# A change to a kernel

A Trainium2 kernel in raw Bass. Each change is traced through the code before it is run; then its result is given, and at the end why.

## The inputs

The reference program's inputs, by name, type and shape:

~~~text
L0_attn_x: float32 [2, 1024, 128]
L0_attn_Wq: float32 [128, 128]
L0_attn_bq: float32 [128]
L0_attn_Wk: float32 [128, 128]
L0_attn_bk: float32 [128]
L0_attn_Wv: float32 [128, 128]
L0_attn_bv: float32 [128]
L0_attn_Wm: float32 [128, 128]
L0_attn_bm: float32 [128]
L0_ffn_Wg: float32 [16, 128]
L0_ffn_We_gate: float32 [16, 64, 128]
L0_ffn_We_up: float32 [16, 64, 128]
L0_ffn_We_down: float32 [16, 128, 64]
L0_ffn_Ws_gate: float32 [256, 128]
L0_ffn_Ws_up: float32 [256, 128]
L0_ffn_Ws_down: float32 [128, 256]
L0_ffn_Wsg: float32 [1, 128]
~~~

## The kernel

This version passes the check below. Parts that the changes do not touch are left out, as marked.

~~~python
import concourse.bass as bass
from concourse import mybir
from contextlib import ExitStack
F32 = mybir.dt.float32
F32R = mybir.dt.float32r
BF16 = mybir.dt.bfloat16
U32 = mybir.dt.uint32
ALU = mybir.AluOpType
ACT = mybir.ActivationFunctionType
AX = mybir.AxisListType
P = 128
D = 128
B, S = 2, 1024
T = B * S
NT = T // P
CH = 512
TC = CH // P
NCH = T // CH
E, MH, SH = 16, 64, 256
EH = E * MH + SH
NF = EH // P
NR = E + 1
H, HS = 16, 8
SCALE = HS ** -0.5
NQ = 4
HQ = H // NQ
TB = S // P
CB = S // CH
ROWS = 9 * HS
SHIFT = ROWS
VC = HS + 1
EPS = 1e-5
BIG = -1e30
HALF0 = [(0, h, i, 0) for i in range(TC) for h in range(HQ)]
HALF1 = [(1, h, i, p) for i in range(TC) for h in range(HQ) for p in range(2)]
OLD = 5
TURNS = HALF0[:OLD] + ["max1"] + HALF0[OLD:] + HALF1[:2] + ["max0"] + HALF1[2:]
NTURN = len(TURNS)
UNITS = [(cc, j) for cc in range(CB) for j in range(TC * (cc + 1))]
NU = len(UNITS)
NN = B * NQ
def unit_shape(cc, j):
    q0 = max(CH * cc, P * j)
    return q0, CH * (cc + 1) - q0, P * j >= CH * cc
def turn_no(N, k):
    if N == NN:
        return NN * NTURN - 1
    return N * NTURN + k - (1 if N or k > OLD else 0)
def turns_at():
    def cost(turn):
        half, h, i, piece = (0, 0, 0, 0) if isinstance(turn, str) else turn
        return 150 + (CH if half > piece else (i + 1) * P)
# ... lines 53 to 65 left out
TURNS_AT = turns_at()
EARLY = TURNS.index(HALF0[-1]) + 1
NPB = 3
G_BANK, U_BANKS, C_BANKS, Y_BANK, FRONT_BANK, SIDE_BANK = 0, (1, 2), (3, 4), 5, 6, 7
O_BANK, A_BANKS, ST_BANKS = 0, (1, 2, 3, 4), (5, 6, 7)
FRONT_BANK2 = 3
EARLY_KS = [k for k in range(EARLY) if k != OLD]
EARLY_TURNS = len(EARLY_KS)
def bank_of(a):
    return FRONT_BANK if a < EARLY_TURNS else A_BANKS[a % len(A_BANKS)]
def macaron(nc, x_in, w_gate, w_up, w_down, w_route, Wq, bq, Wk, bk, Wv, bv, Wm, bm, out):
    ctx = ExitStack()
    with ctx:
        def sb(name, shape, dt=F32):
            return ctx.enter_context(nc.sbuf_tensor(name, shape, dt))
        def sem(name):
            return ctx.enter_context(nc.semaphore(name))
# ... lines 83 to 149 left out
        qf = [v[:, 0:2 * CH].rearrange("p (s t) -> p s t", s=2) for v in spare]
        qr = [v[:, 2 * CH:4 * CH].rearrange("p (s t) -> p s t", s=2) for v in spare]
        qp = [v[:, 4 * CH:7 * CH].bitcast(BF16).rearrange("p (s a t) -> p s a t", s=2, a=3) for v in spare]
        ps = ctx.enter_context(nc.psum_tensor("ps", [P, 8, CH], F32))
        parts = nc.dram_tensor("parts", [B, CB, NQ, 2, 3, HS, HQ, CH], BF16, kind="Internal").ap()
# ... lines 155 to 170 left out
        vstep = sem("vstep")
        out_stored = sem("out_stored")
        FFN_SEMS = ("ve_ready", "pow_done", "xn_ready", "xT_psum", "xTh_ready", "xTl_ready", "lgT_psum", "lgT_ready",
# ... lines 174 to 182 left out
        qf_ready, part0_ready = sem("qf_ready"), sem("part0_ready")
        rest_ready = sem("rest_ready")
        part1_ready, part2_ready = sem("part1_ready"), sem("part2_ready")
        v_ready = sem("v_ready")
        parts_stored = sem("parts_stored")
# ... lines 188 to 191 left out
        o_ready = sem("o_ready")
        ot_psum, at_done = sem("ot_psum"), sem("at_done")
        atT_psum, atT_ready = sem("atT_psum"), sem("atT_ready")
        mo_psum, xa_added = sem("mo_psum"), sem("xa_added")
        blk = ctx.enter_context(nc.Block())
        def ge(eng, s, v):
            if v > 0:
                eng.wait_ge(s, v)
        def xs(c):
            return x[:, c * TC:(c + 1) * TC, :]
# ... lines 202 to 220 left out
            def store_parts(k):
                sp.wait_ge(part2_ready, k + 1)
                for n in range(NQ):
                    sp.dma_start(parts[k // CB, k % CB, n, :, :, :, :, :].rearrange("s a d h t -> (d h) (s a) t"),
                                 qp[k % 2][n * HQ * HS:(n + 1) * HQ * HS, :, :, :].rearrange("p s a t -> p (s a) t"))\
                        .then_inc(parts_stored, 16)
            def load_stack(b, n, chunks):
                for c in chunks:
                    def stacked(w, a0, a1):
                        return parts[b, c, n, w, a0:a1, :, :, :].rearrange("a d h t -> (a d) (h t)")
                    sp.dma_start(Ks[0:ROWS, n, c, :, :].rearrange("r h t -> r (h t)"),
                                 stacked(1, 0, 3).unsqueeze(0).broadcast_to([3, 3 * HS, HQ * CH])).then_inc(stack_loaded[n], 16)
                    for a in range(3):
                        sp.dma_start(Qs[a * 3 * HS:(a + 1) * 3 * HS, n, c, :, :].rearrange("r h t -> r (h t)"),
                                     stacked(0, a, a + 1).unsqueeze(0).broadcast_to([3, HS, HQ * CH])).then_inc(stack_loaded[n], 16)
                    if b and c == 0:
                        sp.dma_start(Qs[SHIFT:SHIFT + 2, n, :, :, :].rearrange("a c h t -> a (c h) t"),
                                     pads[0:2, 0, :].unsqueeze(1).broadcast_to([2, CB * HQ, CH])).then_inc(stack_loaded[n], 16)
            def load_shift(N, half):
                sp.wait_ge(a_done, (turn_no(N, TURNS.index("max0")) if half == 0 else turn_no(N + 1, OLD)) + 1)
                for part in range(2):
                    sp.dma_start(Qs[SHIFT + part:SHIFT + part + 1, N % NQ, half, :, :].rearrange("a h t -> a (h t)"),
                                 srow[:, half, part, :]).then_inc(shift_loaded[half], 16)
# ... lines 244 to 264 left out
                sp.wait_ge(ffn_sems[1]["y_added"], c + 1)
# ... lines 266 to 268 left out
        def _(pool):
            done = [0]
            def step(ins):
                done[0] += 1
                ins.then_inc(const_step, 1)
                pool.wait_ge(const_step, done[0])
            def inv_sqrt(k, ready, done, n):
                pool.wait_ge(ready, n + 1)
                pool.tensor_tensor(rstd[:, k, :], ve[:, k, :], neg_half[:], ALU.pow).then_inc(done, 1)
            def front(s, c):
                inv_sqrt(0, s["ve_ready"], s["pow_done"], c)
            def side(c):
                inv_sqrt(1, ve2_ready, pow2_done, c)
# ... lines 282 to 290 left out
            pool.memset(pads[:, 0, :], 0.0)
            pool.memset(pads[:, 1, :], 1.0).then_inc(pads_done, 1)
            step(pool.memset(sel[:], 0.0))
            routed = sel[:, 0:E * MH // P, :].rearrange("r f (s m) -> r f s m", m=MH)
            shared = sel[:, E * MH // P:NF, :]
            for part in range(3):
                pool.affine_select(out=routed, in_=routed, compare_op=ALU.not_equal, fill=1.0, base=-NR * part,
                                   pattern=[[-P // MH, E * MH // P], [-1, P // MH], [0, MH]], channel_multiplier=1)
                step(pool.affine_select(out=shared, in_=shared, compare_op=ALU.not_equal, fill=1.0,
                                        base=-NR * part - E, pattern=[[0, SH // P], [0, P]], channel_multiplier=1))
            pool.memset(ones_row[:], 1.0).then_inc(sel_done, 1)
            pool.wait_ge(high_parts, 4)
            pool.tensor_tensor(wdl[:], wd_in, wdh[:].bitcast(F32), ALU.subtract).then_inc(wdl_ready, 1)
            def low_h(s, g):
                if g < 0:
                    return
                pool.wait_ge(s["hh_ready"], g + 1)
                pool.tensor_tensor(hl[:, g % 2, :], hid_h[:, g % 2, :], hh[:, g % 2, :].bitcast(F32), ALU.subtract)\
                    .then_inc(s["hl_ready"], 1)
            for c in range(NCH):
                for f in range(NF):
                    low_h(s, c * NF + f - 2)
                    if f == 0 and c + 1 < NCH:
                        front(s, c + 1)
                    if c and f == 5:
                        side(c - 1)
                    if c == 0 and f == 3:
                        pool.memset(Vs[:], 1.0).then_inc(vpads_done, 1)
                    if c == 0 and f == 6:
                        step(pool.memset(mask[:], 0.0))
                        last = mask[:, CH - P:CH]
                        pool.affine_select(out=last, in_=last, compare_op=ALU.is_ge, fill=BIG, base=0,
                                           pattern=[[-1, P]], channel_multiplier=1).then_inc(mask_done, 1)
            low_h(s, NCH * NF - 2)
            low_h(s, NCH * NF - 1)
            side(NCH - 1)
            for U in range(NN * NU):
                cc, j = UNITS[U % NU]
                if unit_shape(cc, j)[2]:
                    pool.wait_ge(exp_done, (U + 1) * HQ)
                    v = pr[:, U % NPB, :, 0:P]
                    pool.affine_select(out=v, in_=v, compare_op=ALU.is_ge, fill=0.0, base=0,
# ... lines 333 to 344 left out
        def _(act):
            class Ffn:
                def __init__(self, s):
                    self.s = s
                def silu(self, c, f):
                    s, g = self.s, c * NF + f
                    act.wait_ge(s["g_psum"], g + 1)
                    ge(act, s["su_done"], g - 1)
                    act.activation(sg[:, f % 2, :], ps[:, G_BANK, :], ACT.Silu).then_inc(s["sg_ready"], 1)
                def evac_xT(self, c, bank=FRONT_BANK):
                    act.wait_ge(self.s["xT_psum"], c + 1)
                    act.activation(xTh[:, c % 2, :], ps[:, bank, :], ACT.Copy).then_inc(self.s["xTh_ready"], 1)
                def evac_lgT(self, c, bank=FRONT_BANK):
                    act.wait_ge(self.s["lgT_psum"], c + 1)
                    act.activation(lgT[:], ps[0:NR, bank, :], ACT.Copy).then_inc(self.s["lgT_ready"], 1)
                def tanh(self, c):
                    act.wait_ge(self.s["dz_ready"], c + 1)
                    act.activation(th[:], dz[:], ACT.Tanh, scale=0.5).then_inc(self.s["th_ready"], 1)
                def evac_cT(self, c, bank=FRONT_BANK):
                    act.wait_ge(self.s["cT_psum"], c + 1)
                    act.activation(cT[:, c % 2, :], ps[0:3 * NR, bank, 0:CH // 2].bitcast(BF16), ACT.Copy)\
                        .then_inc(self.s["cT_ready"], 1)
                def high_h(self, g):
                    if g < 0:
                        return
                    act.wait_ge(self.s["h_ready"], g + 1)
                    ge(act, self.s["h_used"], g - 1)
                    act.activation(hh[:, g % 2, :], hid_h[:, g % 2, :], ACT.Copy).then_inc(self.s["hh_ready"], 1)
                def evac_y(self, c):
                    act.wait_ge(self.s["h_used"], (c + 1) * NF)
                    ge(act, self.s["yb_psum"], c)
                    act.activation(yT, ps[:, Y_BANK, :], ACT.Copy).then_inc(self.s["yT_ready"], 1)
                def run(self, before):
                    for c in range(NCH):
                        for f in range(NF):
                            if c and f == 0:
                                self.evac_cT(c)
                            if c and f == 3:
                                self.evac_y(c - 1)
                            if c + 1 < NCH:
                                if f == 3:
                                    self.evac_xT(c + 1)
                                if f == 5:
                                    self.evac_lgT(c + 1)
                            before(c, f)
                            if c or f:
                                self.silu(c, f)
                            self.high_h(c * NF + f - 2)
                            if f == 7 and c + 1 < NCH:
                                self.tanh(c + 1)
                    self.high_h(NCH * NF - 2)
                    self.high_h(NCH * NF - 1)
                    self.evac_y(NCH - 1)
            def evac_xTa(k, bank=SIDE_BANK):
                act.wait_ge(xTa_psum, k + 1)
                ge(act, v_psum, k)
                act.activation(xTa[:], ps[:, bank, :], ACT.Copy).then_inc(xTa_ready, 1)
            def evac_qk(k, s):
                act.wait_ge(qk_psum, 2 * k + s + 1)
                ge(act, part2_ready, k)
                ge(act, parts_stored, k * NQ * 16)
                bias, scale = (bqs[:, 0:1], SCALE) if s == 0 else (bqk[:, 1:2], 1.0)
                act.activation(qf[k % 2][:, s, :], ps[:, SIDE_BANK, :], ACT.Identity, bias=bias, scale=scale).then_inc(qf_ready, 1)
                act.wait_ge(qf_ready, 2 * k + s + 1)
                act.activation(qp[k % 2][:, s, 0, :], qf[k % 2][:, s, :], ACT.Copy).then_inc(part0_ready, 1)
            def part1(k):
                act.wait_ge(rest_ready, k + 1)
                act.activation(qp[k % 2][:, :, 1, :], qr[k % 2], ACT.Copy).then_inc(part1_ready, 1)
            def side0(c, f):
                if f == 9 and c >= 1:
                    evac_xTa(c - 1)
                if c >= 2:
                    if f == 0:
                        evac_qk(c - 2, 0)
                    if f == 1:
                        evac_qk(c - 2, 1)
                    if f == 3:
                        part1(c - 2)
            def evac_o(K):
                N, cc = K // 2, K % 2
                act.wait_ge(pv_done, N * NU + (TC if cc == 0 else NU))
                if K == 0:
                    act.wait_ge(parts_stored, NCH * NQ * 16)
                act.activation(oT[:, N // NQ, N % NQ, cc * CH:(cc + 1) * CH], ps[:, O_BANK, :], ACT.Copy)\
                    .then_inc(o_ready, 1)
            def evac_atT(k, bank):
                act.wait_ge(atT_psum, k + 1)
                ge(act, mo_psum, k)
                act.activation(atT[:], ps[:, bank, :], ACT.Copy).then_inc(atT_ready, 1)
            def side1(c, f):
                if f == 7 and c < CB:
                    evac_atT(CB + c, SIDE_BANK)
            def high(w, src, loaded):
                act.wait_ge(loaded, 16)
                act.activation(w, src, ACT.Copy).then_inc(high_parts, 1)
# ... lines 440 to 449 left out
            act.wait_ge(attn_w_loaded, 8 * 16)
            act.mul(bqs[:], bqk[:, 0:1], SCALE).then_inc(bqs_ready, 1)
            act.wait_ge(bqs_ready, 1)
            first.run(side0)
            evac_qk(NCH - 2, 0)
            evac_qk(NCH - 2, 1)
            part1(NCH - 2)
            evac_xTa(NCH - 1, FRONT_BANK)
            evac_qk(NCH - 1, 0)
            evac_qk(NCH - 1, 1)
            part1(NCH - 1)
            second = Ffn(ffn_sems[1])
            for U in range(NN * NU):
                N, u = U // NU, U % NU
# ... lines 464 to 483 left out
            evac_o(2 * NN - 1)
            second.silu(0, 0)
            second.evac_cT(0, FRONT_BANK2)
            second.run(side1)
        @blk.tensor
        def _(pe):
            class Ffn:
                def __init__(self, s):
                    self.s = s
                def product(self, dst, high, low, c):
                    pe.matmul(dst, high, xTh[:, c % 2, :], start=True, stop=False)
                    pe.matmul(dst, high, xTl[:, c % 2, :], start=False, stop=False)
                    return pe.matmul(dst, low, xTh[:, c % 2, :], start=False, stop=True)
                def turn_x(self, c, bank=FRONT_BANK):
                    pe.wait_ge(self.s["xn_ready"], c + 1)
                    for t in range(TC):
                        ins = pe.transpose(ps[:, bank, t * P:(t + 1) * P], xn[:, 0, t, :], ident[:])
                    ins.then_inc(self.s["xT_psum"], 1)
                def logits(self, c, bank=FRONT_BANK):
                    pe.wait_ge(self.s["xTl_ready"], c + 1)
                    self.product(ps[0:NR, bank, :], wrh[:], wrl[:], c).then_inc(self.s["lgT_psum"], 1)
                def turn_logits(self, c, bank=FRONT_BANK):
                    pe.wait_ge(self.s["lgT_ready"], c + 1)
                    for t in range(TC):
                        ins = pe.transpose(ps[:, bank, t * NR:(t + 1) * NR], lgT[:, t * P:(t + 1) * P], ident[0:NR, 0:NR])
                    ins.then_inc(self.s["lg_psum"], 1)
                def turn_weights(self, c, bank=FRONT_BANK):
                    pe.wait_ge(self.s["cp_ready"], c + 1)
                    for t in range(TC):
                        ins = pe.transpose(ps[0:3 * NR, bank, 0:CH // 2].bitcast(BF16)[:, t * P:(t + 1) * P],
                                           cp[:, t, :, :].rearrange("p a r -> p (a r)"), identb[:])
                    ins.then_inc(self.s["cT_psum"], 1)
                def up(self, c, f):
                    s, g = self.s, c * NF + f
                    ge(pe, s["sg_ready"], g)
                    self.product(ps[:, G_BANK, :], wgh[:, f, :], wgl[:, f, :], c).then_inc(s["g_psum"], 1)
                    ge(pe, s["su_done"], g - 1)
                    self.product(ps[:, U_BANKS[f % 2], :], wuh[:, f, :], wul[:, f, :], c).then_inc(s["u_psum"], 1)
                def weights(self, c, f):
                    s, g = self.s, c * NF + f
                    if f == 0:
                        pe.wait_ge(s["cT_ready"], c + 1)
                    ge(pe, s["h_ready"], g - 1)
                    pe.matmul(ps[:, C_BANKS[f % 2], :], sel[:, f, :], cT[:, c % 2, :], start=True, stop=True)\
                        .then_inc(s["c_psum"], 1)
                def down(self, g):
                    if g < 0:
                        return
                    c, f = divmod(g, NF)
                    if g == 0:
                        pe.wait_ge(wdl_ready, 1)
                    pe.wait_ge(self.s["hh_ready"], g + 1)
                    if f == 0:
                        ge(pe, self.s["yT_ready"], c)
                    y, high = ps[:, Y_BANK, :], hh[:, f % 2, :]
                    pe.matmul(y, wdh[:, f, :], high, start=f == 0, stop=False)
                    pe.matmul(y, wdl[:, f, :], high, start=False, stop=False)
                    pe.wait_ge(self.s["hl_ready"], g + 1)
                    pe.matmul(y, wdh[:, f, :], hl[:, f % 2, :], start=False, stop=f == NF - 1).then_inc(self.s["h_used"], 1)
                def turn_y(self, c, bank=SIDE_BANK):
                    pe.wait_ge(self.s["yT_ready"], c + 1)
                    for t in range(TC):
                        ins = pe.transpose(ps[:, bank, t * P:(t + 1) * P], yT[:, t * P:(t + 1) * P], ident[:])
                    ins.then_inc(self.s["yb_psum"], 1)
                def run(self, early, after):
                    for c in range(NCH):
                        for f in range(NF):
                            early(c, f, 0)
                            if c or f:
                                self.up(c, f)
                            early(c, f, 1)
                            self.weights(c, f)
                            self.down(c * NF + f - 3)
                            if c + 1 < NCH:
                                if f == 2:
                                    self.turn_x(c + 1)
                                if f == 4:
                                    self.logits(c + 1)
                                if f == 5:
                                    self.turn_logits(c + 1)
                                if f == 9:
                                    self.turn_weights(c + 1)
                            after(c, f)
                    self.down(NCH * NF - 3)
                    self.down(NCH * NF - 2)
                    self.down(NCH * NF - 1)
            first, second = Ffn(ffn_sems[0]), Ffn(ffn_sems[1])
            def turn_xa(k, bank=SIDE_BANK):
                pe.wait_ge(xn2_ready, k + 1)
                for t in range(TC):
                    ins = pe.transpose(ps[:, bank, t * P:(t + 1) * P], xn[:, 1, t, :], ident[:])
                ins.then_inc(xTa_psum, 1)
            def project_qk(k, s):
                if s == 0:
                    pe.wait_ge(xTa_ready, k + 1)
                else:
                    pe.wait_ge(qf_ready, 2 * k + 1)
                pe.matmul(ps[:, SIDE_BANK, :], (wq, wk)[s][:], xTa[:], start=True, stop=True).then_inc(qk_psum, 1)
            def project_v(k):
                pe.wait_ge(qf_ready, 2 * k + 2)
                for t in range(TC):
                    ins = pe.matmul(ps[:, SIDE_BANK, t * P:(t + 1) * P], xTa[:, t * P:(t + 1) * P], wv[:],
                                    start=True, stop=True)
                ins.then_inc(v_psum, 1)
            def side0(c, f):
                if c >= 2:
                    if f == 0:
                        project_qk(c - 2, 1)
                    if f == 1:
                        project_v(c - 2)
                if c >= 1:
                    if f == 4:
                        ge(pe, v_ready, c - 1)
                        first.turn_y(c - 1)
                    if f == 8:
                        turn_xa(c - 1)
                    if f == 9:
                        project_qk(c - 1, 0)
            def a_turn(N, k):
                n, a = N % NQ, turn_no(N, k)
                if k == 0:
                    pe.wait_ge(stack_loaded[n], (4 if N == 0 else 8 if N < NQ else 17) * 16)
                    if N == 0:
                        pe.wait_ge(pads_loaded, 2 * 16)
                if N == 0 and k == EARLY:
                    pe.wait_ge(stack_loaded[0], 8 * 16)
                bank, turn = bank_of(a), TURNS[k]
                ge(pe, a_done, a if a < EARLY_TURNS else max(EARLY_TURNS, a - len(A_BANKS) + 1))
                if turn == "max0" or turn == "max1":
                    if turn == "max0":
                        half, M = 0, N
                        pe.wait_ge(a_done, turn_no(N, TURNS.index(HALF0[-1])) + 1)
                    else:
                        half, M = 1, N - 1
                        pe.wait_ge(max1_ready, M + 1)
                    pe.transpose(ps[0:HQ * TC, bank, 0:P],
                                 mmx[:, M % 2, half, :, :].rearrange("p h i -> p (h i)"), ident[:]).then_inc(a_psum, 1)
                    return
                half, h, i, piece = turn
                w = CH if half > piece else (i + 1) * P
                pe.matmul(ps[:, bank, 0:w], Qs[:, n, half, h, i * P:(i + 1) * P], Ks[:, n, piece, h, 0:w],
                          start=True, stop=True).then_inc(a_psum, 1)
            def early(c, f, half):
                if c == NCH - 1 and 2 * f < EARLY_TURNS:
                    if f == half == 0:
                        pe.wait_ge(first.s["cT_ready"], NCH)
                    a_turn(0, EARLY_KS[2 * f + half])
            def scores_t(U, h):
                N, (cc, j) = U // NU, UNITS[U % NU]
                n, i = N % NQ, U * HQ + h
                ge(pe, exp_done, i - 2)
                if h == 0 and j == 0:
                    pe.wait_ge(shift_loaded[cc], (N + 1) * 2 * 16)
                w = unit_shape(cc, j)[1]
                pe.matmul(ps[:, ST_BANKS[i % 3], 0:w],
                          Ks[:, n, j // TC, h, (j % TC) * P:(j % TC + 1) * P],
                          Qs[:, n, cc, h, CH - w:CH], start=True, stop=True).then_inc(st_psum, 1)
            def pv(U):
# ... lines 642 to 652 left out
                ins.then_inc(pv_done, 1)
            def turn_o(k, i, bank):
                for n in range(NQ):
                    t0 = (k % CB) * CH + i * P
                    ins = pe.transpose(ps[:, bank, n * P:(n + 1) * P], oT[:, k // CB, n, t0:t0 + P], ident[:])
                ins.then_inc(ot_psum, 1)
            def turn_at(k, bank):
                pe.wait_ge(at_done, (k + 1) * TC)
                for t in range(TC):
                    ins = pe.transpose(ps[:, bank, t * P:(t + 1) * P], at[:, t, :], ident[:])
                ins.then_inc(atT_psum, 1)
            def project_out(k, bank):
                pe.wait_ge(atT_ready, k + 1)
                for t in range(TC):
                    v = ps[:, bank, t * P:(t + 1) * P]
                    pe.matmul(v, atT[:, t * P:(t + 1) * P], wm[:], start=True, stop=False)
                    ins = pe.matmul(v, ones_row[:], bmr[:], start=False, stop=True)
                ins.then_inc(mo_psum, 1)
            def side1(c, f):
                k = CB + c
                if c < CB:
                    if f < TC:
                        if f == 0:
                            pe.wait_ge(o_ready, 2 * NN)
                            ge(pe, xa_added, k if c else 0)
                        else:
                            pe.wait_ge(at_done, k * TC + f)
                        turn_o(k, f, SIDE_BANK)
                    if f == 6:
                        ge(pe, second.s["y_added"], c)
                        turn_at(k, SIDE_BANK)
                    if f == 8:
                        project_out(k, SIDE_BANK)
                if c and f == 4:
                    if c < CB:
                        pe.wait_ge(at_done, (k + 1) * TC)
                    else:
                        pe.wait_ge(xa_added, NCH)
                    second.turn_y(c - 1)
            pe.wait_ge(ident_done, 1)
            first.turn_x(0)
            pe.wait_ge(wrl_ready, 1)
# ... lines 695 to 758 left out
        def _(dve):
            steps = [0]
            def step(ins):
                steps[0] += 1
                ins.then_inc(vstep, 1)
                dve.wait_ge(vstep, steps[0])
            def statistics(k, c, ready):
                for t in range(TC):
                    ins = dve.bn_stats(st[:, k, t, :], x[:, c * TC + t, :])
                step(ins)
                for t in range(TC):
                    ins = dve.bn_aggr(mv[:, k, t, :], st[:, k, t, :])
                step(ins)
                dve.tensor_scalar(ve[:, k, :], mv[:, k, :, 1], EPS, None, ALU.add).then_inc(ready, 1)
            def normalise_x(k, c, done, xn_ready):
                dve.wait_ge(done, c + 1)
                for t in range(TC):
                    ins = dve.tensor_scalar(xn[:, k, t, :], x[:, c * TC + t, :], mv[:, k, t, 0:1], rstd[:, k, t:t + 1],
                                            ALU.subtract, ALU.mult)
                ins.then_inc(xn_ready, 1)
            class Ffn:
                def __init__(self, s):
                    self.s = s
                def stats(self, c):
                    statistics(0, c, self.s["ve_ready"])
                def norm(self, c):
                    ge(dve, self.s["xT_psum"], c)
                    normalise_x(0, c, self.s["pow_done"], self.s["xn_ready"])
                def low_xT(self, c, bank=FRONT_BANK):
                    dve.wait_ge(self.s["xTh_ready"], c + 1)
                    dve.tensor_tensor(xTl[:, c % 2, :], ps[:, bank, :], xTh[:, c % 2, :].bitcast(F32), ALU.subtract)\
                        .then_inc(self.s["xTl_ready"], 1)
                def route(self, c, bank=FRONT_BANK):
                    s = self.s
                    dve.wait_ge(s["lg_psum"], c + 1)
                    dve.tensor_copy(lg[:], ps[:, bank, 0:TC * NR].rearrange("p (t r) -> p t r", r=NR)).then_inc(s["lg_read"], 1)
                    dve.wait_ge(s["lg_read"], c + 1)
                    for t in range(TC):
                        ins = dve.max(mx8[:, t, :], lg[:, t, 0:E])
                    step(ins)
                    dve.tensor_tensor(dz[:, 0, :], mx8[:, :, 1], mx8[:, :, 0], ALU.subtract)
                    dve.tensor_copy(dz[:, 1, :], lg[:, :, E]).then_inc(s["dz_ready"], 1)
                def experts(self, c):
                    for t in range(TC):
                        ins = dve.max_index(ix8[:, t, :], mx8[:, t, :], lg[:, t, 0:E])
                    step(ins)
                    step(dve.tensor_copy(ixf[:], ix8[:, :, 0:2]))
                    numbers = iota_e[:].unsqueeze(1).broadcast_to([P, TC, E])
                    dve.tensor_tensor(e1[:], numbers, ixf[:, :, 0:1].broadcast_to([P, TC, E]), ALU.is_equal)
                    step(dve.tensor_tensor(e2[:], numbers, ixf[:, :, 1:2].broadcast_to([P, TC, E]), ALU.is_equal))
                def weigh(self, c):
                    s = self.s
                    dve.wait_ge(s["th_ready"], c + 1)
                    step(dve.tensor_scalar(rw[:, 0:2, :], th[:], 1.0, 0.25, ALU.add, ALU.mult))
                    dve.tensor_copy(cf[:, :, E], rw[:, 1, :])
                    step(dve.tensor_scalar(rw[:, 2, :], rw[:, 0, :], -1.0, 0.5, ALU.mult, ALU.add))
                    dve.tensor_tensor(e1[:], e1[:], rw[:, 2, :].unsqueeze(2).broadcast_to([P, TC, E]), ALU.mult)
                    step(dve.tensor_tensor(e2[:], e2[:], rw[:, 0, :].unsqueeze(2).broadcast_to([P, TC, E]), ALU.mult))
                    step(dve.tensor_tensor(cf[:, :, 0:E], e1[:], e2[:], ALU.add))
                    ge(dve, s["cT_psum"], c)
                    step(dve.tensor_copy(cp[:, :, 0, :], cf[:]))
                    step(dve.tensor_tensor(cr[:], cf[:], cp[:, :, 0, :], ALU.subtract))
                    step(dve.tensor_copy(cp[:, :, 1, :], cr[:]))
                    dve.tensor_tensor(cp[:, :, 2, :], cr[:], cp[:, :, 1, :], ALU.subtract).then_inc(s["cp_ready"], 1)
                def times_u(self, g):
                    s, f = self.s, g % NF
                    dve.wait_ge(s["sg_ready"], g + 1)
                    dve.wait_ge(s["u_psum"], g + 1)
                    ge(dve, s["h_ready"], g - 2)
                    dve.tensor_tensor(su[:, g % 3, :], ps[:, U_BANKS[f % 2], :], sg[:, f % 2, :], ALU.mult).then_inc(s["su_done"], 1)
                def times_c(self, g):
                    if g < 0:
                        return
                    s, f = self.s, g % NF
                    dve.wait_ge(s["su_done"], g + 1)
                    dve.wait_ge(s["c_psum"], g + 1)
                    ge(dve, s["hl_ready"], g - 1)
                    dve.tensor_tensor(hid_h[:, f % 2, :], ps[:, C_BANKS[f % 2], :], su[:, g % 3, :], ALU.mult).then_inc(s["h_ready"], 1)
                def add_y(self, c, bank=SIDE_BANK):
                    dve.wait_ge(self.s["yb_psum"], c + 1)
                    dve.tensor_tensor(xs(c), ps[:, bank, :].rearrange("p (t d) -> p t d", d=D), xs(c), ALU.add)\
                        .then_inc(self.s["y_added"], 1)
                def run(self, early, after):
                    for c in range(NCH):
                        for f in range(NF):
                            early(c, f, 0)
                            self.times_u(c * NF + f)
                            if c and f == 5:
                                self.add_y(c - 1)
                            early(c, f, 1)
                            self.times_c(c * NF + f - 1)
                            if c + 1 < NCH:
                                if f == 0:
                                    self.stats(c + 1)
                                if f == 1:
                                    self.norm(c + 1)
                                if f == 3:
                                    self.low_xT(c + 1)
                                if f == 6:
                                    self.route(c + 1)
                                if f == 7:
                                    self.experts(c + 1)
                                if f == 8:
                                    self.weigh(c + 1)
                            after(c, f)
                    self.times_c(NCH * NF - 1)
            first, second = Ffn(ffn_sems[0]), Ffn(ffn_sems[1])
            def stats_a(k):
                dve.wait_ge(first.s["y_added"], k + 1)
                statistics(1, k, ve2_ready)
            def norm_a(k):
                ge(dve, xTa_psum, k)
                normalise_x(1, k, pow2_done, xn2_ready)
            def rest(k):
                dve.wait_ge(part0_ready, 2 * k + 2)
                dve.tensor_tensor(qr[k % 2], qf[k % 2], qp[k % 2][:, :, 0, :], ALU.subtract).then_inc(rest_ready, 1)
            def add_v(k):
                dve.wait_ge(v_psum, k + 1)
                j = (k % CB) * TC
                if k == 0:
                    dve.wait_ge(vpads_done, 1)
                dve.tensor_tensor(Vs[:, k // CB, j:j + TC, :, 0:HS],
                                  ps[:, SIDE_BANK, :].rearrange("p (t h d) -> p t h d", h=H, d=HS),
                                  bvb[:].rearrange("p (h d) -> p h d", d=HS).unsqueeze(1).broadcast_to([P, TC, H, HS]),
                                  ALU.add).then_inc(v_ready, 1)
            def part2(k):
                dve.wait_ge(part1_ready, k + 1)
                dve.tensor_tensor(qp[k % 2][:, :, 2, :], qr[k % 2], qp[k % 2][:, :, 1, :], ALU.subtract).then_inc(part2_ready, 1)
            def side0(c, f):
                if c >= 1:
                    if f == 5:
                        stats_a(c - 1)
                    if f == 7:
                        norm_a(c - 1)
                if c >= 2:
                    if f == 2:
                        rest(c - 2)
                    if f == 3:
                        add_v(c - 2)
                    if f == 4:
                        part2(c - 2)
            def early(c, f, half):
                if c == NCH - 1 and 2 * f < EARLY_TURNS:
                    a_turn(0, EARLY_KS[2 * f + half])
            def a_turn(N, k):
                a = turn_no(N, k)
                dve.wait_ge(a_psum, a + 1)
                bank, turn = bank_of(a), TURNS[k]
                if turn == "max0" or turn == "max1":
                    half = int(turn[3])
                    ge(dve, shift_loaded[half], (N - half) * 2 * 16)
                    step(dve.tensor_scalar(srow[:, half, 0, :], ps[0:HQ * TC, bank, 0:P], -1.0, None, ALU.mult))
                    dve.scalar_tensor_tensor(out=srow[:, half, 1, :], in0=ps[0:HQ * TC, bank, 0:P], scalar=-1.0,
                                             in1=srow[:, half, 0, :], op0=ALU.mult, op1=ALU.subtract).then_inc(a_done, 1)
                    return
                half, h, i, piece = turn
                dst = m2[:, N % 2, h, i, piece:piece + 1] if half else mmx[:, N % 2, 0, h, i:i + 1]
                if half > piece:
                    dve.reduce_max(dst, ps[:, bank, :], AX.X).then_inc(a_done, 1)
                else:
                    w = (i + 1) * P
                    dve.tensor_tensor_reduce(out=ps[:, bank, 0:w], in0=ps[:, bank, 0:w], in1=mask[:, CH - w:CH], scale=1.0,
                                             scalar=-3e38, op0=ALU.add, op1=ALU.max, accum_out=dst).then_inc(a_done, 1)
                if k == NTURN - 1:
                    dve.wait_ge(a_done, a + 1)
                    dve.tensor_tensor(mmx[:, N % 2, 1, :, :], m2[:, N % 2, :, :, 0], m2[:, N % 2, :, :, 1],
                                      ALU.max).then_inc(max1_ready, 1)
            def normalise(k, i, bank):
                dve.wait_ge(ot_psum, k * TC + i + 1)
                heads = ps[:, bank, :].rearrange("p (h v) -> p h v", v=32)
                step(dve.reciprocal(rec[:, i, :], heads[:, :, HS]))
                if i == 0:
                    ge(dve, atT_psum, k)
                dve.tensor_tensor(at[:, i, :].rearrange("p (h d) -> p h d", d=HS), heads[:, :, 0:HS],
                                  rec[:, i, :].unsqueeze(2).broadcast_to([P, H, HS]), ALU.mult).then_inc(at_done, 1)
            def add_out(k, bank):
                dve.wait_ge(mo_psum, k + 1)
                dve.tensor_tensor(xs(k), ps[:, bank, :].rearrange("p (t d) -> p t d", d=D), xs(k), ALU.add).then_inc(xa_added, 1)
            def side1(c, f):
                if c < CB:
                    if 1 <= f <= TC:
                        normalise(CB + c, f - 1, SIDE_BANK)
                    if f == 9:
                        add_out(CB + c, SIDE_BANK)
                        dve.wait_ge(xa_added, CB + c + 1)
            def low(n, w, src, high):
                dve.wait_ge(high_parts, n)
                dve.tensor_tensor(w, src, high.bitcast(F32), ALU.subtract).then_inc(low_parts, 1)
            dve.wait_ge(x_first_loaded, 16)
            first.stats(0)
            first.norm(0)
            dve.wait_ge(high_parts, 1)
            dve.tensor_tensor(wrl[:], wr_in, wrh[:].bitcast(F32), ALU.subtract).then_inc(wrl_ready, 1)
            first.low_xT(0)
            low(2, wgl[:], wg_in, wgh[:])
# ... lines 954 to 956 left out
            first.experts(0)
            first.weigh(0)
            dve.wait_ge(x_rest_loaded, 16)
            dve.wait_ge(attn_w_loaded, 8 * 16)
            first.run(early, side0)
            for k in range(EARLY, NTURN):
                a_turn(0, k)
                if k == EARLY + 3:
                    rest(NCH - 2)
                if k == EARLY + 4:
                    first.add_y(NCH - 1, FRONT_BANK)
                    stats_a(NCH - 1)
                if k == EARLY + 6:
                    part2(NCH - 2)
                if k == EARLY + 8:
                    norm_a(NCH - 1)
                if k == EARLY + 9:
                    add_v(NCH - 2)
                if k == EARLY + 20:
                    rest(NCH - 1)
                if k == EARLY + 22:
                    add_v(NCH - 1)
                if k == EARLY + 24:
                    part2(NCH - 1)
            for N in range(1, NN):
                for k in range(NTURN):
                    a_turn(N, k)
# ... lines 984 to 986 left out
            add_out(0, A_BANKS[1])
            dve.wait_ge(xa_added, 1)
            for i in range(TC):
                normalise(1, i, A_BANKS[i])
# ... lines 991 to 993 left out
            add_out(1, A_BANKS[1])
            dve.wait_ge(xa_added, 2)
            second.route(0, FRONT_BANK2)
            second.experts(0)
            second.weigh(0)
            second.run(lambda c, f, half: None, side1)
            second.add_y(NCH - 1)
_OUT = ("out_dram", (B, S, D))
def kernel(**inputs):
# ... lines 1003 to 1021 left out
    args = [nc.dram_tensor(n, v.shape, mybir.dt.from_np(v.dtype), kind="ExternalInput").ap() for n, v in arrays.items()]
    args.append(nc.dram_tensor(_OUT[0], (T, D), F32, kind="ExternalOutput").ap())
# ... lines 1024 to 1027 left out
~~~

## The check

Each version is built for the chip and then run in the instruction-level simulator with its race detector on. The run must end, and the outputs must be finite and agree with the reference within bounds. A version can fail by a data race, a semaphore race, a deadlock, NaN or inf, wrong values, a read of memory that it has not written, or a refusal by the build. The simulator fills memory that was never written with NaN and refuses most reads of bytes that still belong to an earlier tile.

## Change 1, to the kernel above

~~~diff
--- before.py
+++ after.py
@@ -71,6 +71,7 @@
 FRONT_BANK2 = 3
 EARLY_KS = [k for k in range(EARLY) if k != OLD]
 EARLY_TURNS = len(EARLY_KS)
+SECOND_Y = {(CB, 0): 0, (CB, 4): 1, (NCH - 1, 4): 2}
 def bank_of(a):
     return FRONT_BANK if a < EARLY_TURNS else A_BANKS[a % len(A_BANKS)]
 def macaron(nc, x_in, w_gate, w_up, w_down, w_route, Wq, bq, Wk, bk, Wv, bv, Wm, bm, out):
@@ -312,7 +313,7 @@
                     low_h(s, c * NF + f - 2)
                     if f == 0 and c + 1 < NCH:
                         front(s, c + 1)
-                    if c and f == 5:
+                    if c and f == 6:
                         side(c - 1)
                     if c == 0 and f == 3:
                         pool.memset(Vs[:], 1.0).then_inc(vpads_done, 1)
@@ -323,7 +324,17 @@
                                            pattern=[[-1, P]], channel_multiplier=1).then_inc(mask_done, 1)
             low_h(s, NCH * NF - 2)
             low_h(s, NCH * NF - 1)
+            def rest(k):
+                pool.wait_ge(part0_ready, 2 * k + 2)
+                pool.tensor_tensor(qr[k % 2], qf[k % 2], qp[k % 2][:, :, 0, :], ALU.subtract).then_inc(rest_ready, 1)
+            def part2(k):
+                pool.wait_ge(part1_ready, k + 1)
+                pool.tensor_tensor(qp[k % 2][:, :, 2, :], qr[k % 2], qp[k % 2][:, :, 1, :], ALU.subtract).then_inc(part2_ready, 1)
+            rest(NCH - 2)
             side(NCH - 1)
+            part2(NCH - 2)
+            rest(NCH - 1)
+            part2(NCH - 1)
             for U in range(NN * NU):
                 cc, j = UNITS[U % NU]
                 if unit_shape(cc, j)[2]:
@@ -374,11 +385,9 @@
                     act.wait_ge(self.s["h_used"], (c + 1) * NF)
                     ge(act, self.s["yb_psum"], c)
                     act.activation(yT, ps[:, Y_BANK, :], ACT.Copy).then_inc(self.s["yT_ready"], 1)
-                def run(self, before):
+                def run(self, before, after):
                     for c in range(NCH):
                         for f in range(NF):
-                            if c and f == 0:
-                                self.evac_cT(c)
                             if c and f == 3:
                                 self.evac_y(c - 1)
                             if c + 1 < NCH:
@@ -389,7 +398,10 @@
                             before(c, f)
                             if c or f:
                                 self.silu(c, f)
+                            if c and f == 0:
+                                self.evac_cT(c)
                             self.high_h(c * NF + f - 2)
+                            after(c, f)
                             if f == 7 and c + 1 < NCH:
                                 self.tanh(c + 1)
                     self.high_h(NCH * NF - 2)
@@ -401,11 +413,12 @@
                 act.activation(xTa[:], ps[:, bank, :], ACT.Copy).then_inc(xTa_ready, 1)
             def evac_qk(k, s):
                 act.wait_ge(qk_psum, 2 * k + s + 1)
-                ge(act, part2_ready, k)
-                ge(act, parts_stored, k * NQ * 16)
+                ge(act, part2_ready, k - 1)
                 bias, scale = (bqs[:, 0:1], SCALE) if s == 0 else (bqk[:, 1:2], 1.0)
                 act.activation(qf[k % 2][:, s, :], ps[:, SIDE_BANK, :], ACT.Identity, bias=bias, scale=scale).then_inc(qf_ready, 1)
+            def part0(k, s):
                 act.wait_ge(qf_ready, 2 * k + s + 1)
+                ge(act, parts_stored, (k - 1) * NQ * 16)
                 act.activation(qp[k % 2][:, s, 0, :], qf[k % 2][:, s, :], ACT.Copy).then_inc(part0_ready, 1)
             def part1(k):
                 act.wait_ge(rest_ready, k + 1)
@@ -418,6 +431,12 @@
                         evac_qk(c - 2, 0)
                     if f == 1:
                         evac_qk(c - 2, 1)
+            def side0_after(c, f):
+                if c >= 2:
+                    if f == 0:
+                        part0(c - 2, 0)
+                    if f == 1:
+                        part0(c - 2, 1)
                     if f == 3:
                         part1(c - 2)
             def evac_o(K):
@@ -450,13 +469,17 @@
             act.wait_ge(attn_w_loaded, 8 * 16)
             act.mul(bqs[:], bqk[:, 0:1], SCALE).then_inc(bqs_ready, 1)
             act.wait_ge(bqs_ready, 1)
-            first.run(side0)
+            first.run(side0, side0_after)
             evac_qk(NCH - 2, 0)
+            part0(NCH - 2, 0)
             evac_qk(NCH - 2, 1)
+            part0(NCH - 2, 1)
             part1(NCH - 2)
             evac_xTa(NCH - 1, FRONT_BANK)
             evac_qk(NCH - 1, 0)
+            part0(NCH - 1, 0)
             evac_qk(NCH - 1, 1)
+            part0(NCH - 1, 1)
             part1(NCH - 1)
             second = Ffn(ffn_sems[1])
             for U in range(NN * NU):
@@ -484,7 +507,7 @@
             evac_o(2 * NN - 1)
             second.silu(0, 0)
             second.evac_cT(0, FRONT_BANK2)
-            second.run(side1)
+            second.run(side1, lambda c, f: None)
         @blk.tensor
         def _(pe):
             class Ffn:
@@ -513,10 +536,11 @@
                         ins = pe.transpose(ps[0:3 * NR, bank, 0:CH // 2].bitcast(BF16)[:, t * P:(t + 1) * P],
                                            cp[:, t, :, :].rearrange("p a r -> p (a r)"), identb[:])
                     ins.then_inc(self.s["cT_psum"], 1)
-                def up(self, c, f):
+                def up(self, c, f, between=lambda: None):
                     s, g = self.s, c * NF + f
                     ge(pe, s["sg_ready"], g)
                     self.product(ps[:, G_BANK, :], wgh[:, f, :], wgl[:, f, :], c).then_inc(s["g_psum"], 1)
+                    between()
                     ge(pe, s["su_done"], g - 1)
                     self.product(ps[:, U_BANKS[f % 2], :], wuh[:, f, :], wul[:, f, :], c).then_inc(s["u_psum"], 1)
                 def weights(self, c, f):
@@ -549,7 +573,9 @@
                     for c in range(NCH):
                         for f in range(NF):
                             early(c, f, 0)
-                            if c or f:
+                            if c and f == 0:
+                                self.up(c, f, lambda: self.turn_weights(c))
+                            elif c or f:
                                 self.up(c, f)
                             early(c, f, 1)
                             self.weights(c, f)
@@ -561,8 +587,6 @@
                                     self.logits(c + 1)
                                 if f == 5:
                                     self.turn_logits(c + 1)
-                                if f == 9:
-                                    self.turn_weights(c + 1)
                             after(c, f)
                     self.down(NCH * NF - 3)
                     self.down(NCH * NF - 2)
@@ -624,10 +648,8 @@
                 pe.matmul(ps[:, bank, 0:w], Qs[:, n, half, h, i * P:(i + 1) * P], Ks[:, n, piece, h, 0:w],
                           start=True, stop=True).then_inc(a_psum, 1)
             def early(c, f, half):
-                if c == NCH - 1 and 2 * f < EARLY_TURNS:
-                    if f == half == 0:
-                        pe.wait_ge(first.s["cT_ready"], NCH)
-                    a_turn(0, EARLY_KS[2 * f + half])
+                if c == NCH - 1 and 1 <= f <= EARLY_TURNS // 2:
+                    a_turn(0, EARLY_KS[2 * (f - 1) + half])
             def scores_t(U, h):
                 N, (cc, j) = U // NU, UNITS[U % NU]
                 n, i = N % NQ, U * HQ + h
@@ -671,24 +693,23 @@
             def side1(c, f):
                 k = CB + c
                 if c < CB:
-                    if f < TC:
-                        if f == 0:
-                            pe.wait_ge(o_ready, 2 * NN)
-                            ge(pe, xa_added, k if c else 0)
-                        else:
-                            pe.wait_ge(at_done, k * TC + f)
-                        turn_o(k, f, SIDE_BANK)
+                    if f == 0:
+                        pe.wait_ge(o_ready, 2 * NN)
+                        ge(pe, xa_added, k if c else 0)
+                        turn_o(k, 0, SIDE_BANK)
+                        turn_o(k, 1, FRONT_BANK)
+                    if f in (2, 4):
+                        pe.wait_ge(at_done, k * TC + f // 2)
+                        turn_o(k, 1 + f // 2, SIDE_BANK)
                     if f == 6:
-                        ge(pe, second.s["y_added"], c)
                         turn_at(k, SIDE_BANK)
                     if f == 8:
                         project_out(k, SIDE_BANK)
-                if c and f == 4:
-                    if c < CB:
-                        pe.wait_ge(at_done, (k + 1) * TC)
-                    else:
+                if (c, f) in SECOND_Y:
+                    if c == CB:
                         pe.wait_ge(xa_added, NCH)
-                    second.turn_y(c - 1)
+                    ge(pe, second.s["y_added"], SECOND_Y[c, f])
+                    second.turn_y(SECOND_Y[c, f])
             pe.wait_ge(ident_done, 1)
             first.turn_x(0)
             pe.wait_ge(wrl_ready, 1)
@@ -843,15 +864,9 @@
                         for f in range(NF):
                             early(c, f, 0)
                             self.times_u(c * NF + f)
-                            if c and f == 5:
-                                self.add_y(c - 1)
                             early(c, f, 1)
                             self.times_c(c * NF + f - 1)
                             if c + 1 < NCH:
-                                if f == 0:
-                                    self.stats(c + 1)
-                                if f == 1:
-                                    self.norm(c + 1)
                                 if f == 3:
                                     self.low_xT(c + 1)
                                 if f == 6:
@@ -861,6 +876,10 @@
                                 if f == 8:
                                     self.weigh(c + 1)
                             after(c, f)
+                            if f == 1 and c + 1 < NCH:
+                                self.norm(c + 1)
+                            if f == 9 and c + 2 < NCH:
+                                self.stats(c + 2)
                     self.times_c(NCH * NF - 1)
             first, second = Ffn(ffn_sems[0]), Ffn(ffn_sems[1])
             def stats_a(k):
@@ -887,6 +906,7 @@
             def side0(c, f):
                 if c >= 1:
                     if f == 5:
+                        first.add_y(c - 1)
                         stats_a(c - 1)
                     if f == 7:
                         norm_a(c - 1)
@@ -898,8 +918,8 @@
                     if f == 4:
                         part2(c - 2)
             def early(c, f, half):
-                if c == NCH - 1 and 2 * f < EARLY_TURNS:
-                    a_turn(0, EARLY_KS[2 * f + half])
+                if c == NCH - 1 and 1 <= f <= EARLY_TURNS // 2:
+                    a_turn(0, EARLY_KS[2 * (f - 1) + half])
             def a_turn(N, k):
                 a = turn_no(N, k)
                 dve.wait_ge(a_psum, a + 1)
@@ -936,11 +956,16 @@
                 dve.tensor_tensor(xs(k), ps[:, bank, :].rearrange("p (t d) -> p t d", d=D), xs(k), ALU.add).then_inc(xa_added, 1)
             def side1(c, f):
                 if c < CB:
-                    if 1 <= f <= TC:
-                        normalise(CB + c, f - 1, SIDE_BANK)
+                    if f == 1:
+                        normalise(CB + c, 0, SIDE_BANK)
+                        normalise(CB + c, 1, FRONT_BANK)
+                    if f in (3, 5):
+                        normalise(CB + c, (f + 1) // 2, SIDE_BANK)
                     if f == 9:
                         add_out(CB + c, SIDE_BANK)
                         dve.wait_ge(xa_added, CB + c + 1)
+                if (c, f - 1) in SECOND_Y:
+                    second.add_y(SECOND_Y[c, f - 1])
             def low(n, w, src, high):
                 dve.wait_ge(high_parts, n)
                 dve.tensor_tensor(w, src, high.bitcast(F32), ALU.subtract).then_inc(low_parts, 1)
@@ -957,27 +982,19 @@
             first.experts(0)
             first.weigh(0)
             dve.wait_ge(x_rest_loaded, 16)
+            first.stats(1)
             dve.wait_ge(attn_w_loaded, 8 * 16)
             first.run(early, side0)
             for k in range(EARLY, NTURN):
                 a_turn(0, k)
-                if k == EARLY + 3:
-                    rest(NCH - 2)
                 if k == EARLY + 4:
                     first.add_y(NCH - 1, FRONT_BANK)
                     stats_a(NCH - 1)
-                if k == EARLY + 6:
-                    part2(NCH - 2)
                 if k == EARLY + 8:
                     norm_a(NCH - 1)
-                if k == EARLY + 9:
                     add_v(NCH - 2)
-                if k == EARLY + 20:
-                    rest(NCH - 1)
                 if k == EARLY + 22:
                     add_v(NCH - 1)
-                if k == EARLY + 24:
-                    part2(NCH - 1)
             for N in range(1, NN):
                 for k in range(NTURN):
                     a_turn(N, k)
@@ -995,6 +1012,7 @@
             dve.wait_ge(xa_added, 2)
             second.route(0, FRONT_BANK2)
             second.experts(0)
+            second.stats(1)
             second.weigh(0)
             second.run(lambda c, f, half: None, side1)
             second.add_y(NCH - 1)
~~~

### Trace

1. Hunks in order.
- `SECOND_Y` maps (2,0), (2,4), (3,4) to chunks 0, 1, 2.
- Pool: `side(c-1)` moves from f=5 to f=6, and `rest`/`part2` for k=2,3 come to Pool (qf, qr, qp; rest_ready, part2_ready).
- ACT: `evac_cT` goes after `silu`. `part0` is split from `evac_qk`, with waits part2_ready ≥ k-1 and parts_stored ≥ (k-1)*64.
- PE: `turn_weights(c)` moves into `up(c,0)` (bank 6). Early turns run at f=1..8.
- PE second pass: `turn_o` alternates over SIDE_BANK 7 and FRONT_BANK 6, and `turn_y` follows SECOND_Y.
- DVE: `stats` moves to f=9 for c+2, `norm` goes after `after`, and `add_y` moves into side0/side1. `normalise` runs at f=1 (twice), 3, 5, and the tail `rest`/`part2` are removed.

2. Sizes: EH=1280, NF=10, NCH=4, CB=2, TC=4. HALF0 has 16 entries, EARLY=17 and EARLY_TURNS=16. New early turns use index 2*(f-1)+half, which is 0..15 for f=1..8, so every early turn is issued once on PE and on DVE.

3. Is bank 6 free for early turn a=0, now that the cT wait is deleted? `weights(3,0)` executes `pe.wait_ge(s["cT_ready"], c + 1)`, i.e. 4, at f=0, before the turn at f=1. Closed.

4. Can `turn_weights` inside `up` block? PE issues the G product, then waits cp_ready c+1 from `weigh(c)` at DVE f=8 of c-1. ACT at f=0 runs `silu` (needs that G product), then `evac_cT` (needs cT_psum). PE then reaches `weights`. No cycle. `turn_x(c+1)` at f=2 overwrites bank 6 only after the cT_ready wait.

5. Pool `rest(2)`: part0_ready ≥ 6 comes from ACT's `part0(2,1)`. Could Pool's part2_ready increment stand in for DVE's `part2(1)`? Pool has first passed `low_h` for g=39, which needs hh_ready 40, hence h_ready 40, which DVE increments after its side0 work at c=3. Ordered. The operands are SBUF fp32/bf16 and the Pool op is an elementwise subtract, with no PSUM. `side(3)` follows `rest(2)`, whose inputs do not depend on `norm_a(3)`, so no loop forms.

6. qf slot: `evac_qk(2)` overwrites slot 0 after part2_ready 1, meaning `part2(0)` finished. `evac_qk(3)` waits 2. qp: `part0(2)` waits parts_stored 64 and `part0(3)` waits 128. Could a later store's increments fill that count? The SP order lines are partly left out. In the old code, `part2(1)` on DVE followed a turn needing stack chunk 0, and `part2(2)` followed turn EARLY, needing stack_loaded[0] ≥ 8*16. SP must therefore have loaded those chunks, hence waited for their stores, before storing the next chunk. No fault is shown.

7. Statistics: the first pass has `stats(1)` before the run, then `stats(2)` at c=0 f=9 and `stats(3)` at c=1 f=9. Each follows `norm` of the previous chunk, which has waited pow_done, so ve is free; mv is rewritten only behind the `step` wait in `statistics`, and rstd only behind Pool's wait for ve_ready. In the second pass, `stats(2)` at c=0 f=9 follows `add_out(2)` and `dve.wait_ge(xa_added, CB + c + 1)` = 3. For c=1 the value is 4. Closed.

8. Second-pass y: `evac_y(1)` at c=2 f=3 waits yb_psum 1, given by `turn_y(0)` at c=2 f=0. `evac_y(2)` at c=3 f=3 waits 2, given at c=2 f=4. The final one waits 3, given at c=3 f=4. No deadlock. What yT is a view of is left out, so whether its longer life meets another buffer cannot be judged.

9. Second-pass `turn_o`, c=0, k=2; at_done starts at 8. At f=0 PE writes i=0 to bank 7 and i=1 to bank 6. For c=1, bank 6 was released by the cT_ready wait in `weights(1,0)`. DVE at f=1 runs `normalise` 0 and 1, so at_done reaches 9, then 10. `turn_x(c+1)` into bank 6 waits xn_ready, which `norm` raises after both. Closed for bank 6.

10. Bank 7: at f=2 PE executes `pe.wait_ge(at_done, k * TC + f // 2)` = 9, and `normalise(2,0)` has then read bank 7. It writes i=2. DVE at f=3 runs `normalise(2,2,SIDE_BANK)`, raising at_done to 11. At f=4 PE waits at_done ≥ 8+2 = 10 and writes i=3 to bank 7. Value 10 was already reached at f=1 by the bank 6 block. The reader of the i=2 data only signals 11.

11. Does another PE wait at f=4 cover that read? `up(0,4)`: sg_ready 4 is ACT's silu through f=3, and su_done 3 is DVE `times_u` at f=2. `weights`: h_ready 3 is `times_c` of f=2, issued at DVE f=3 before `after`. `down(1)`: hh_ready 2 and hl_ready 2 are earlier still. `logits(1)`: xTl_ready 2 comes from `low_xT(1)` at DVE f=3, also before `after(0,3)`. `turn_y` is not called at c=0. Every one precedes `normalise(2,2)`, whose reciprocal and multiply both read bank 7. Nothing orders PE's transposes after those reads.

12. The same holds for c=1, k=3: the wait is 14 while 15 is needed. The Trainium skill's PSUM page says a TensorE write and a VectorE read in one bank and quadrant must be kept apart by semaphore. The hardware neither stalls nor arbitrates.

13. Remaining: `turn_at` at f=6 waits at_done (k+1)*TC = 12, which covers the last reader. `turn_y(0)` at c=2 f=0 waits xa_added 4. `turn_y(1)` at f=4 waits y_added 1 and `turn_y(2)` waits 2. All closed.

14. Forecast: the earlier passes show no fault. The first one met is in the second FFN pass at c=0, f=4, where PE overwrites SIDE_BANK while DVE's `normalise(2,2)` may still be reading it. The missing order exists on every schedule. Wrong values could follow, but the race detector should report the unordered PSUM access first.

Verdict before the run: it fails with a data race (chance of passing: 5 in 100).

### Result

The version failed with a data race.

~~~text
PsumBankConflict: PSUM bank conflict (core 0): PE WRITE(ps) and the earlier DVE READ(ps) both use PSUM bank 7, partitions 0-31, and nothing orders them: the earlier instruction is DVE instruction #1061 and engine PE is only synchronized with DVE instructions through #1060.
Prior Instruction I-7550 : DVE Reciprocal wait:S[ot_psum]>=11 out=[dt.float32@rec_set+32:[[64, 128], [1, 16]]] in=[dt.float32@ps_set+3592:[[4096, 128], [32, 16]]]  update:S[vstep]++1
Current Instruction I-5217 :  PE Matmult wait:S[at_done]>=10 out=[dt.float32@ps_set+3584:[[4096, 128], [1, 128]]] in=[dt.float32@ident_set:[[128, 128], [1, 128]], dt.float32@oT_set+4480:[[8192, 128], [1, 128]]] start_tensor_calc=True stop_tensor_calc=True is_transpose=True tile_size=(128, 128) tile_position=(0, 0) 
~~~

## Trying a fix

Steps 10 to 12 found it: PE's wait S[at_done]>=10 at f=4 admits the write at ps_set+3584, bank 7, while DVE's Reciprocal, released by ot_psum>=11, reads the same bank. The wait must count `normalise(k, 2, SIDE_BANK)`, so `f // 2` becomes `f - 1`.

~~~diff
--- before.py
+++ after.py
@@ -700,5 +700,5 @@
                         turn_o(k, 1, FRONT_BANK)
                     if f in (2, 4):
-                        pe.wait_ge(at_done, k * TC + f // 2)
+                        pe.wait_ge(at_done, k * TC + f - 1)
                         turn_o(k, 1 + f // 2, SIDE_BANK)
                     if f == 6:
~~~

The wait stays at 9 for f=2 and becomes 11 for f=4, and 13 and 15 for k=3. DVE raises 11 at f=3 from the i=2 block that PE issued at f=2, so no cycle forms. Bank 6 stays covered by `xn_ready`. The open risk lies after this point: `yT` now holds chunk 0 until c=2, f=0, and what it is a view of is left out. Chance of passing: 88 in 100.

The patched version passed the check.

The run confirms that the one changed wait removes the report and that nothing behind it fails the check, the longer life of `yT` included; the patched version was not run on a chip. It cures the fault. The overlap that it removes, of block 3's transposes with `normalise(k, 2, SIDE_BANK)`, is the fault itself. Both k=2 and k=3 pass through the same line, and no second place to mend shows. The change's other hunks passed together; no run tested one alone.

## Why change 1 failed

Before the change, every block of `turn_o` in the second pass used bank 7, and the wait `k * TC + f` counted the reader of the block just before, so it also covered every earlier reader of that bank.

The rule is on the Trainium skill's PSUM page: accesses by two engines to one bank and quadrant need a semaphore between them. The chip does not arbitrate, so an overlap there raises `PSUM_COLLISION` and can corrupt the read.

The trace in hindsight. Steps 10 and 11 decided it, and they hold: 10 shows that the bank 6 block already supplies the awaited count, and 11 finds that the PE's other waits are met before `normalise(2, 2)`. Step 1's summary is inexact where it says that `turn_o` alternates over banks 7 and 6: only block 1 goes to bank 6, as steps 9 and 10 state. Step 12's second site is the same line and is mended with it. Step 6 inferred the SP order and step 8 left the `yT` view open, both on left-out lines. The patched version leaves those parts of the change as they are, so the simulator objects to neither, which settles nothing about the chip.

To carry over. When blocks that took turns in one PSUM bank are spread over two, recompute each reuse wait from the last reader of that same bank, since a shared counter also advances for the other bank's blocks.
